# Moving the attention softmax's row scores, segment maxima and row ends from SBUF scratch into PSUM banks 1, 2 and 3

A Trainium2 kernel in raw Bass, reviewed for correctness before it was run.

## The reference

~~~python
import numpy as np
import jax
import jax.numpy as jnp
def _softmax(x, axis=-1):
    return jax.nn.softmax(x, axis=axis)
def _gelu(x):
    return jax.nn.gelu(x, approximate=True)
def _silu(x):
    return jax.nn.silu(x)
def _sigmoid(x):
    return jax.nn.sigmoid(x)
def _layernorm(x, axis=-1, eps=1e-05):
    m = jnp.mean(x, axis=axis, keepdims=True)
    v = jnp.var(x, axis=axis, keepdims=True)
    return (x - m) / jnp.sqrt(v + eps)
def _scatter_add(tgt, idx, src, axis=0):
    return tgt.at[idx].add(src)
def _segment_sum(src, seg, n):
    return jax.ops.segment_sum(src, seg, n)
kernel_name = 'mk_gnn_preln_d4_gnn_r8_cc646c'
def setup_inputs(seed: int=0):
    np.random.seed(seed)
    _w = jnp.asarray
    def _rec_inputs():
        import jax
        import jax.numpy as jnp
        _gk = jax.random.key(seed)
        x = -0.0003713 + 1 * jax.random.normal(jax.random.fold_in(_gk, 1), (6250, 128), jnp.float32)
        _s = jax.random.randint(jax.random.fold_in(_gk, 2), (100000,), 0, 6250, jnp.int32)
        _d = jax.random.randint(jax.random.fold_in(_gk, 3), (100000,), 0, 6250, jnp.int32)
        _loop = jnp.arange(6250, dtype=jnp.int32)
        src = jnp.concatenate([_s, _d, _loop])
        dst = jnp.concatenate([_d, _s, _loop])
        _o = jnp.argsort(dst, stable=True)
        src = src[_o]
        dst = dst[_o]
        edge_attr_48 = 5.93493e-05 + 1.00006 * jax.random.normal(jax.random.fold_in(_gk, 13), (206250, 48), jnp.float32)
        return (x, src, dst, edge_attr_48)
    x, src, dst, edge_attr_48 = _rec_inputs()
    def _L0_gnn_setup():
        import jax, jax.numpy as jnp
        import numpy as np
        N_NODES = 12500
        N_EDGES = 200000
        D_IN = 128
        D_OUT = 128
        key = jax.random.key(seed)
        k1, k2, k3, k4, k5 = jax.random.split(key, 5)
        feat = jax.random.normal(k1, (N_NODES, D_IN), dtype=jnp.float32)
        src = jax.random.randint(k2, (N_EDGES,), 0, N_NODES, dtype=jnp.int32)
        dst = jax.random.randint(k3, (N_EDGES,), 0, N_NODES, dtype=jnp.int32)
        w_self = jax.random.normal(k4, (D_IN, D_OUT), dtype=jnp.float32) / np.sqrt(D_IN).astype(np.float32)
        w_neigh = jax.random.normal(k5, (D_IN, D_OUT), dtype=jnp.float32) / np.sqrt(D_IN).astype(np.float32)
        b_neigh = jnp.zeros((D_OUT,), dtype=jnp.float32)
        return {'feat': feat, 'w_self': w_self, 'w_neigh': w_neigh, 'b_neigh': b_neigh, 'src': src, 'dst': dst}
    _L0_gnn_all = _L0_gnn_setup()
    _L0_gnn_in = {k: v for k, v in _L0_gnn_all.items() if k in ('w_self', 'w_neigh', 'b_neigh')}
    del _L0_gnn_all
    def _L1_gnn_setup():
        import jax, jax.numpy as jnp
        import numpy as np
        N = 6250
        E = 75000
        D = 128
        G = 8
        EPS = 1e-05
        key = jax.random.key(seed)
        ks = jax.random.split(key, 8)
        x = jax.random.normal(ks[0], (N, D), dtype=jnp.float32)
        edge_index = jax.random.randint(ks[1], (2, E), 0, N)
        batch = jnp.sort(jax.random.randint(ks[2], (N,), 0, G))
        s = 1.0 / np.sqrt(D)
        Wl = jax.random.normal(ks[3], (D, D), dtype=jnp.float32) * s
        bl = jax.random.normal(ks[4], (D,), dtype=jnp.float32) * s
        Wr = jax.random.normal(ks[5], (D, D), dtype=jnp.float32) * s
        return {'x': x, 'edge_index': edge_index, 'batch': batch, 'num_graphs': G, 'Wl': Wl, 'bl': bl, 'Wr': Wr, 'gn_weight': jnp.ones((D,), jnp.float32), 'gn_bias': jnp.zeros((D,), jnp.float32), 'mean_scale': jnp.ones((D,), jnp.float32)}
    _L1_gnn_all = _L1_gnn_setup()
    _L1_gnn_in = {k: v for k, v in _L1_gnn_all.items() if k in ('Wl', 'bl', 'Wr', 'gn_weight', 'gn_bias', 'mean_scale')}
    del _L1_gnn_all
    def _L2_gnn_setup():
        import jax, jax.numpy as jnp
        import numpy as np
        N, E, D = (6250, 78125, 128)
        L, H, C = (3, 4, 32)
        NEG_SLOPE = 0.2
        def _gat_layer(x, src, dst, W_i, a_src_i, a_dst_i, b_i):
            n = x.shape[0]
            h = (x @ W_i).reshape(n, H, C)
            es = jnp.einsum('nhc,hc->nh', h, a_src_i)
            ed = jnp.einsum('nhc,hc->nh', h, a_dst_i)
            e = es[src] + ed[dst]
            e = jnp.where(e > 0, e, NEG_SLOPE * e)
            m = jax.ops.segment_max(e, dst, num_segments=n)
            p = jnp.exp(e - m[dst])
            denom = jax.ops.segment_sum(p, dst, num_segments=n)
            alpha = p / denom[dst]
            msg = alpha[:, :, None] * h[src]
            out = jax.ops.segment_sum(msg, dst, num_segments=n)
            return out.reshape(n, H * C) + b_i
        key = jax.random.key(seed)
        ks = jax.random.split(key, 6)
        x = jax.random.normal(ks[0], (N, D), dtype=jnp.float32)
        edge_index = jax.random.randint(ks[1], (2, E), 0, N, dtype=jnp.int32)
        W = jax.random.normal(ks[2], (L, D, H * C), dtype=jnp.float32) * 0.1
        att_src = jax.random.normal(ks[3], (L, H, C), dtype=jnp.float32) * 0.1
        att_dst = jax.random.normal(ks[4], (L, H, C), dtype=jnp.float32) * 0.1
        bias = jnp.zeros((L, H * C), dtype=jnp.float32)
        return {'x': x, 'edge_index': edge_index, 'W': W, 'att_src': att_src, 'att_dst': att_dst, 'bias': bias}
    _L2_gnn_all = _L2_gnn_setup()
    _L2_gnn_in = {k: v for k, v in _L2_gnn_all.items() if k in ('W', 'att_src', 'att_dst', 'bias')}
    del _L2_gnn_all
    def _L3_gnn_setup():
        import jax, jax.numpy as jnp
        import numpy as np
        N, E, NODE_D, EDGE_D, GLOB_D, HID, B = (12500, 200000, 128, 48, 16, 256, 64)
        key = jax.random.key(seed)
        ks = jax.random.split(key, 9)
        x = jax.random.normal(ks[0], (N, NODE_D), dtype=jnp.float32)
        edge_index = jax.random.randint(ks[1], (2, E), 0, N, dtype=jnp.int32)
        edge_attr = jax.random.normal(ks[2], (E, EDGE_D), dtype=jnp.float32)
        u = jax.random.normal(ks[3], (B, GLOB_D), dtype=jnp.float32)
        batch = jnp.sort(jax.random.randint(ks[4], (N,), 0, B, dtype=jnp.int32))
        in_dim = NODE_D + 3 * EDGE_D + GLOB_D
        s1 = 1.0 / np.sqrt(in_dim)
        s2 = 1.0 / np.sqrt(HID)
        W1 = jax.random.uniform(ks[5], (in_dim, HID), jnp.float32, -s1, s1)
        b1 = jax.random.uniform(ks[6], (HID,), jnp.float32, -s1, s1)
        W2 = jax.random.uniform(ks[7], (HID, NODE_D), jnp.float32, -s2, s2)
        b2 = jax.random.uniform(ks[8], (NODE_D,), jnp.float32, -s2, s2)
        return {'x': x, 'edge_index': edge_index, 'edge_attr': edge_attr, 'u': u, 'batch': batch, 'W1': W1, 'b1': b1, 'W2': W2, 'b2': b2}
    _L3_gnn_all = _L3_gnn_setup()
    _L3_gnn_in = {k: v for k, v in _L3_gnn_all.items() if k in ('u', 'W1', 'b1', 'W2', 'b2')}
    del _L3_gnn_all
    return {'x': x, 'src': src, 'dst': dst, 'edge_attr_48': edge_attr_48, 'L0_gnn_w_self': _L0_gnn_in['w_self'], 'L0_gnn_w_neigh': _L0_gnn_in['w_neigh'], 'L0_gnn_b_neigh': _L0_gnn_in['b_neigh'], 'L1_gnn_Wl': _L1_gnn_in['Wl'], 'L1_gnn_bl': _L1_gnn_in['bl'], 'L1_gnn_Wr': _L1_gnn_in['Wr'], 'L1_gnn_gn_weight': _L1_gnn_in['gn_weight'], 'L1_gnn_gn_bias': _L1_gnn_in['gn_bias'], 'L1_gnn_mean_scale': _L1_gnn_in['mean_scale'], 'L2_gnn_W': _L2_gnn_in['W'], 'L2_gnn_att_src': _L2_gnn_in['att_src'], 'L2_gnn_att_dst': _L2_gnn_in['att_dst'], 'L2_gnn_bias': _L2_gnn_in['bias'], 'L3_gnn_u': _L3_gnn_in['u'], 'L3_gnn_W1': _L3_gnn_in['W1'], 'L3_gnn_b1': _L3_gnn_in['b1'], 'L3_gnn_W2': _L3_gnn_in['W2'], 'L3_gnn_b2': _L3_gnn_in['b2']}
def reference(x, src, dst, edge_attr_48, L0_gnn_w_self, L0_gnn_w_neigh, L0_gnn_b_neigh, L1_gnn_Wl, L1_gnn_bl, L1_gnn_Wr, L1_gnn_gn_weight, L1_gnn_gn_bias, L1_gnn_mean_scale, L2_gnn_W, L2_gnn_att_src, L2_gnn_att_dst, L2_gnn_bias, L3_gnn_u, L3_gnn_W1, L3_gnn_b1, L3_gnn_W2, L3_gnn_b2):
    import jax
    import jax.numpy as jnp
    def _L0_gnn_ref(feat, w_self, w_neigh, b_neigh, src, dst):
        import jax, jax.numpy as jnp
        import numpy as np
        N_NODES = 12500
        N_EDGES = 200000
        D_IN = 128
        D_OUT = 128
        n = feat.shape[0]
        msg_sum = jax.ops.segment_sum(feat[src], dst, num_segments=n)
        deg = jax.ops.segment_sum(jnp.ones_like(dst, dtype=feat.dtype), dst, num_segments=n)
        h_neigh = msg_sum / jnp.maximum(deg, 1.0)[:, None]
        return feat @ w_self + h_neigh @ w_neigh + b_neigh
    def _L1_gnn_ref(x, edge_index, batch, num_graphs, Wl, bl, Wr, gn_weight, gn_bias, mean_scale):
        import jax, jax.numpy as jnp
        import numpy as np
        N = 6250
        E = 75000
        D = 128
        G = 8
        EPS = 1e-05
        n = x.shape[0]
        src, dst = (edge_index[0], edge_index[1])
        ones_e = jnp.ones(src.shape[0], dtype=x.dtype)
        deg = jax.ops.segment_sum(ones_e, dst, num_segments=n)
        agg = jax.ops.segment_sum(x[src], dst, num_segments=n)
        agg = agg / jnp.maximum(deg, 1.0)[:, None]
        f = agg @ Wl.T + bl + x @ Wr.T
        f = jax.nn.gelu(f, approximate=False)
        ones_n = jnp.ones(n, dtype=x.dtype)
        cnt = jax.ops.segment_sum(ones_n, batch, num_segments=num_graphs)[:, None]
        mean = jax.ops.segment_sum(f, batch, num_segments=num_graphs) / cnt
        out = f - mean_scale * mean[batch]
        var = jax.ops.segment_sum(out * out, batch, num_segments=num_graphs) / cnt
        out = out / jnp.sqrt(var[batch] + EPS) * gn_weight + gn_bias
        return out + x
    def _L2_gnn_ref(x, edge_index, W, att_src, att_dst, bias):
        import jax, jax.numpy as jnp
        import numpy as np
        N, E, D = (6250, 78125, 128)
        L, H, C = (3, 4, 32)
        NEG_SLOPE = 0.2
        def _gat_layer(x, src, dst, W_i, a_src_i, a_dst_i, b_i):
            n = x.shape[0]
            h = (x @ W_i).reshape(n, H, C)
            es = jnp.einsum('nhc,hc->nh', h, a_src_i)
            ed = jnp.einsum('nhc,hc->nh', h, a_dst_i)
            e = es[src] + ed[dst]
            e = jnp.where(e > 0, e, NEG_SLOPE * e)
            m = jax.ops.segment_max(e, dst, num_segments=n)
            p = jnp.exp(e - m[dst])
            denom = jax.ops.segment_sum(p, dst, num_segments=n)
            alpha = p / denom[dst]
            msg = alpha[:, :, None] * h[src]
            out = jax.ops.segment_sum(msg, dst, num_segments=n)
            return out.reshape(n, H * C) + b_i
        n = x.shape[0]
        loops = jnp.arange(n, dtype=edge_index.dtype)
        src = jnp.concatenate([edge_index[0], loops])
        dst = jnp.concatenate([edge_index[1], loops])
        for i in range(L):
            x = jax.nn.elu(_gat_layer(x, src, dst, W[i], att_src[i], att_dst[i], bias[i]))
        return x
    def _L3_gnn_ref(x, edge_index, edge_attr, u, batch, W1, b1, W2, b2):
        import jax, jax.numpy as jnp
        import numpy as np
        N, E, NODE_D, EDGE_D, GLOB_D, HID, B = (12500, 200000, 128, 48, 16, 256, 64)
        col = edge_index[1]
        n = x.shape[0]
        out1 = jax.ops.segment_sum(edge_attr, col, num_segments=n)
        mx = jax.ops.segment_max(edge_attr, col, num_segments=n)
        cnt = jax.ops.segment_sum(jnp.ones((edge_attr.shape[0],), edge_attr.dtype), col, num_segments=n)
        has = (cnt > 0)[:, None]
        out2 = jnp.where(has, mx, 0.0)
        out3 = out1 / jnp.maximum(cnt, 1.0)[:, None]
        feat = jnp.concatenate([x, out1, out2, out3, u[batch]], axis=1)
        h = jax.nn.relu(feat @ W1 + b1)
        out = h @ W2 + b2
        return out + x
    edge_index = jnp.stack([src, dst])
    batch0 = jnp.zeros((6250,), jnp.int32)
    h = jnp.maximum(_layernorm(x, axis=-1), 0.0)
    x = x + _L0_gnn_ref(h, L0_gnn_w_self, L0_gnn_w_neigh, L0_gnn_b_neigh, src, dst)
    h = jnp.maximum(_layernorm(x, axis=-1), 0.0)
    x = x + _L1_gnn_ref(h, edge_index, batch0, 8, L1_gnn_Wl, L1_gnn_bl, L1_gnn_Wr, L1_gnn_gn_weight, L1_gnn_gn_bias, L1_gnn_mean_scale)
    h = jnp.maximum(_layernorm(x, axis=-1), 0.0)
    x = x + _L2_gnn_ref(h, edge_index, L2_gnn_W, L2_gnn_att_src, L2_gnn_att_dst, L2_gnn_bias)
    h = jnp.maximum(_layernorm(x, axis=-1), 0.0)
    x = x + _L3_gnn_ref(h, edge_index, edge_attr_48, L3_gnn_u, batch0, L3_gnn_W1, L3_gnn_b1, L3_gnn_W2, L3_gnn_b2)
    return x
_drawn_inputs = setup_inputs
def setup_inputs(seed=0):
    import zlib
    import numpy as np
    out = dict(_drawn_inputs(seed))
    spreads = {'L0_gnn_b_neigh': (0.0, 0.1),
     'L1_gnn_gn_weight': (1.0, 0.2),
     'L1_gnn_gn_bias': (0.0, 0.1),
     'L1_gnn_mean_scale': (1.0, 0.2),
     'L2_gnn_bias': (0.0, 0.1)}
    factors = {'L2_gnn_att_src': 3.822,
     'L2_gnn_att_dst': 8.0,
     'L3_gnn_u': 2.984,
     'L3_gnn_b1': 8.0,
     'L3_gnn_b2': 4.444}
    for name, (base, spread) in spreads.items():
        noise = np.random.default_rng([zlib.crc32(name.encode()), seed]).standard_normal(out[name].shape)
        drawn = base * np.exp(spread * noise) if base else spread * noise
        out[name] = jnp.asarray(drawn.astype(out[name].dtype))
    for name, factor in factors.items():
        out[name] = (out[name] * factor).astype(out[name].dtype)
    return out
~~~

## The kernel before

This version passed the check below.

Parts that the change does not touch are left out, as marked.

~~~python
from collections import namedtuple
from contextlib import ExitStack
import concourse.bass as bass
from concourse import mybir
P = 128
D = 128
HEADS = 4
HC = D // HEADS
HW = HC + 1
AW = HEADS * HW
ROW = AW + HEADS
TW = ROW + HEADS
LAYERS = 3
EA = 48
UD = 16
HID = 256
ROUND = 8
GROUP = 32
TG = 7
SD_W = 2 * P + 4
EPS = 1e-5
SLOPE = 0.2
PARTS = 3
LEAD = 8
BATCH = 4
SCAN_CHUNKS = 4
SCAN = SCAN_CHUNKS * P
STATS_LAYERS = 2
SUB = 2
SUB_SHIFT = 1
UNIT = 16 // SUB
RING = 4 * UNIT
CELL_GROUP = 128 // SUB
PAIR = 2
BUFS = 4
PW = 3 * D + 2
EDGE_START = -4.0e37
FAR = -1.0e30
EDGE_FAR = -3.0e38
F32 = mybir.dt.float32
I32 = mybir.dt.int32
BF16 = mybir.dt.bfloat16
ALU = mybir.AluOpType
ACT = mybir.ActivationFunctionType
AX = mybir.AxisListType
DVE_E = mybir.EngineType.DVE
PE_E = mybir.EngineType.PE
BOUNDED = "tile indices are clamped to the last tile when the table is made"
Geometry = namedtuple("Geometry", "nodes edges tiles chunks slots blocks rows groups cell_blocks")
def geometry(nodes, edges):
    tiles = -(-nodes // (P * TG)) * TG
    chunks = -(-edges // P)
    slots = -(-(chunks + tiles - 1) // (2 * GROUP)) * 2 * GROUP
    blocks = slots // P if slots % P == 0 else slots // P + 1
    cell_blocks = -(-(chunks + tiles * P // SUB - 1) // P)
    return Geometry(nodes=nodes, edges=edges, tiles=tiles, chunks=chunks, slots=slots,
                    blocks=blocks, rows=blocks * P, groups=slots // GROUP, cell_blocks=cell_blocks)
def build_graph_network(nc, g, a, out):
    NT, NS, NB, NR, NG = g.tiles, g.slots, g.blocks, g.rows, g.groups
    NTG = NT // TG
    KB = g.cell_blocks
    CELL_SLOTS = KB * P // CELL_GROUP
    CG = -(-(g.chunks + NT * P // SUB - 1) // CELL_GROUP)
    PER_BLOCK = P // CELL_GROUP
    CELLS = NT * SUB
    BW = CELLS * CELL_GROUP
    FREE = 1
    STEPS = GROUP // BATCH + 1
    NBATCH = GROUP // BATCH
    FREE_REGIONS = 1 + FREE
    table = nc.dram_tensor("row_table", [NT * P, ROW], F32).ap()
    edge_cells = nc.dram_tensor("edge_cells", [NR, 2 * P], F32).ap()
    cell_rows = nc.dram_tensor("cell_rows", [CG, P, BW], BF16).ap()
    change_rows = nc.dram_tensor("change_rows", [NR, P + 1], F32).ap()
    dst_rows = nc.dram_tensor("dst_rows", [NR + GROUP, P], BF16).ap()
    MASK_ROWS = NB + 1
    slot_masks = nc.dram_tensor("slot_masks", [3, MASK_ROWS * P + 1], F32).ap()
    segment_flags = nc.dram_tensor("segment_flags", [2, NR * P], BF16).ap()
    x_saved = nc.dram_tensor("x_saved", [NT * P, D], F32).ap()
    edge_stats = nc.dram_tensor("edge_stats", [NR * P, 2 * EA], F32).ap()
    with ExitStack() as ctx:
        def sb(name, shape, dt=F32):
            return ctx.enter_context(nc.sbuf_tensor(name, shape, dt))
        def sem(name):
            return ctx.enter_context(nc.semaphore(name))
        def sems(stage, names):
            return namedtuple(stage, names)(*[sem(f"{stage}_{n}") for n in names.split()])
        ctx.enter_context(nc.allow_non_contiguous_dma(reason="tables of indices, a few KB"))
        bank = ctx.enter_context(nc.psum_tensor("bank", [P, 8, 512], F32))
        SCRATCH = 6 * TG * D + max(3 * TG * EA, TG * D)
        DENSE = NT * PW // 2 + 1 + BUFS * BW // 2 + RING * (P + CELLS) // 2 + 2 * P + D + 2
        ARENA = max(NT * ROW + 2 * GROUP * ROW + GROUP * P + SCRATCH, DENSE)
        arena = sb("arena", [P, ARENA])
        taken = [0]
        def carve(size):
            taken[0] += size
            return arena[:, taken[0] - size:taken[0]]
        x_mem = sb("x_mem", [P, max(NT * D, P * KB + 2 * CELL_GROUP)])
        X = x_mem[:, 0:NT * D].rearrange("p (t d) -> p t d", d=D)
        H = carve(NT * ROW).rearrange("p (t w) -> p t w", w=ROW)
        acc = sb("acc", [P, NT * ROW])
        dst_local = sb("dst_local", [P, NR + 2 * GROUP])
        src_of = sb("src_of", [P, NR + 2 * GROUP])
        last_edge = sb("last_edge", [P, NR + 2 * GROUP], BF16)
        offsets = sb("offsets", [64, NR + 2 * GROUP], I32)
        dst_score = sb("dst_score", [P, NT * HEADS])
        dst_parts = sb("dst_parts", [P, NT * PARTS * HEADS], BF16)
        gathered = carve(2 * GROUP * ROW).rearrange("p (k w) -> p k w", w=ROW)
        pick = carve(GROUP * P).rearrange("p (k e) -> p k e", e=P)
# ... lines 110 to 118 left out
        KEYS = max(2 * P, CELLS * PAIR)
# ... lines 120 to 133 left out
        w2 = sb("w2", [P, 2, D])
        bias_row = sb("bias_row", [PARTS, D])
        bias_parts = sb("bias_parts", [PARTS, D], BF16)
        part_ones = sb("part_ones", [PARTS, P], BF16)
        node_bias = sb("node_bias", [P, 2, D])
        att_bias = sb("att_bias", [PARTS, LAYERS, D])
        w_tab = sb("w_tab", [D, LAYERS, TW])
        tab_bias = sb("tab_bias", [PARTS, LAYERS, TW], BF16)
        norm_par = sb("norm_par", [P, 3, D])
        u0 = sb("u0", [UD, 1])
        b1 = sb("b1", [P, 2])
        WEIGHTS = 2 * LAYERS * HEADS + 18 + LAYERS
        GW = TG * D
        scratch_mem = carve(SCRATCH)
        def over(start, parts, *shape):
            size = 1
            for n in shape:
                size *= n
            v = scratch_mem[0:parts, start:start + size]
            return v.rearrange("p (a b) -> p a b", a=shape[0]) if len(shape) == 2 else v
        xc, sq, xn, tr_a, tr_b = (over(n * GW, P, TG, D) for n in range(5))
        tr_c = over(5 * GW, EA, TG, P)
        cat = over(6 * GW, P, TG, 3 * EA)
        tr_d, tr_e = (over(n * GW, P, TG, D) for n in (5, 6))
        att_part = scratch_mem[0:PARTS, 0:PARTS * LAYERS * D // 2].bitcast(BF16).rearrange(
            "p (m n d) -> p m n d", m=PARTS, n=LAYERS)
        att_own = over(2 * GW, PARTS, LAYERS, D)
        bias_own = over(2 * GW + LAYERS * D, PARTS, D)
        bias_part = scratch_mem[0:PARTS, PARTS * LAYERS * D // 2:PARTS * (LAYERS + 1) * D // 2].bitcast(BF16).rearrange(
            "p (m d) -> p m d", m=PARTS)
        turned_own, turned_mean = (tr_a, tr_d), (tr_b, tr_e)
        ln_stats = sb("ln_stats", [P, TG, 6])
        ln_mean_var = sb("ln_mean_var", [P, TG, 2])
        ln_root = sb("ln_root", [P, 2, TG])
        ln_coef = sb("ln_coef", [P, 2, TG])
        rest = sb("rest", [P, TG, HEADS])
        minus_one = sb("minus_one", [P, 1])
        minus_part = sb("minus_part", [P, 1])
        ea_in = x_mem[0:2 * EA, 0:2 * SCAN].rearrange("p (b e) -> p b e", b=2)
        ea_max = x_mem[0:2 * EA, 2 * SCAN:3 * SCAN]
        ea_sum = x_mem[0:2 * EA, 3 * SCAN:4 * SCAN]
        ea_flag = x_mem[0:2 * EA, 4 * SCAN:6 * SCAN].bitcast(BF16).rearrange("p (b m e) -> p b m e", b=2, m=2)
        ea_out = x_mem[:, 6 * SCAN:6 * SCAN + 4 * SCAN_CHUNKS * 2 * EA].rearrange(
            "p (b s c w) -> p b s c w", b=2, s=2, c=SCAN_CHUNKS)
        ea_now = bank[0:2 * EA, 0, 0:SCAN]
        half_of = sb("half_of", [2, 2 * EA], BF16)
        bound = sb("bound", [P, 2], I32)
        bound_f = sb("bound_f", [P, 4])
        on_bound = sb("on_bound", [P, 2, NT])
        carry_diag = sb("carry_diag", [EA, 2 * EA])
        carry_row = sb("carry_row", [P, 2 * EA])
        start_flag = over(0, GROUP, 2, HEADS * P)
        end_flag = over(1024, GROUP, 2, HEADS * P)
        seg_f = over(2048, GROUP, 512)
        seg_m = over(2560, GROUP, 512)
        score_rows = over(3072, GROUP, HEADS * P)
        raw, score = (over(3584 + n * P, P, HEADS, GROUP) for n in range(2))
        row_ends = over(3840, GROUP, 2 * GROUP)
        cross_rows = over(3840 + 2 * GROUP, GROUP, 2 * GROUP)
        prob = bank[:, 1, 0:HEADS * GROUP].rearrange("p (h s) -> p h s", h=HEADS)
        masks = sb("masks", [HEADS, 2, 3, GROUP + 1])
        carry_f = sb("carry_f", [HEADS, GROUP + 1])
        carry_b = sb("carry_b", [HEADS, GROUP + 1])
        cross = sb("cross", [GROUP, 2, GROUP])
        pick_t = scratch_mem[:, 3968:3968 + GROUP * P // 2].bitcast(BF16).rearrange("p (k e) -> p k e", k=GROUP)
        log_scale = sb("log_scale", [1, HEADS])
        old_scale = sb("old_scale", [P, HEADS])
        acc_f = acc[:, :]
        big = gathered[:, :, :].rearrange("p a b -> p (a b)")
        at = 2 * NB * P
        sd_row = big[:, at:at + NB * SD_W].bitcast(I32).rearrange("p (k c) -> p k c", k=NB)
        dst_row = big[:, at + NB * SD_W:at + NB * (SD_W + P + 1)].rearrange("p (k c) -> p k c", k=NB)
        def part(n):
            return big[:, n * NB * P:(n + 1) * NB * P]
        src_now, edge_now, edge_before = (part(n).bitcast(I32).rearrange("p (k c) -> p k c", k=NB) for n in (2, 3, 4))
        edge_cmp = part(1).bitcast(I32).rearrange("p (k c) -> p k c", k=NB)
        sel = part(0)[:, 0:4 * P].rearrange("p (r q) -> p r q", r=4)
        pick_f = pick[:, :, :].rearrange("p a b -> p (a b)")
        cells = pick_f[:, 0:2 * NB * P].rearrange("p (k c) -> p k c", k=NB)
        src_row, is_last = (pick_f[:, n * NB * P:(n + 1) * NB * P].rearrange("p (k c) -> p k c", k=NB) for n in (0, 1))
        flag_a, flag_b = (scratch_mem[:, 5 * GW + n * NB * P // 2:5 * GW + (n + 1) * NB * P // 2].bitcast(BF16)
                          .rearrange("p (k c) -> p k c", k=NB) for n in range(2))
        change = scratch_mem[:, 0:NB * (P + 1)].rearrange("p (k c) -> p k c", k=NB)
        half = NB * (P + 1) + P
        dst_bf = scratch_mem[:, half:half + NB * P // 2].bitcast(BF16).rearrange("p (k c) -> p k c", k=NB)
        dst_tail = scratch_mem[0:GROUP, half + NB * P // 2:half + (NB + 1) * P // 2].bitcast(BF16)
        tile_cols = over(half + (NB + 1) * P // 2, P, NB, 33)
        w_turned = over(4 * GW, P, LAYERS, P)
        cell_now = [acc_f[:, n * NB * P:(n + 1) * NB * P].bitcast(I32).rearrange("p (k c) -> p k c", k=NB)
                    for n in range(2)]
        hot_lo = acc_f[:, 0:2 * NB * P].rearrange("p (k c) -> p k c", c=P)
        hot_hi = acc_f[:, 2 * NB * P:2 * NB * P + NB * (KB + NB)].rearrange("p (k c) -> p k c", k=NB)
# ... lines 226 to 253 left out
        X_LAST = big[:, 0:NT * D].rearrange("p (t d) -> p t d", d=D)
        x_last_flat = big[:, 0:NT * D]
        EARLY = GROUP * ROW // D
# ... lines 257 to 263 left out
        SLOTS = KB + NB
# ... lines 265 to 267 left out
        merge_at, merge_hi, merge_lo = (merge[:, n, :, :] for n in range(3))
        win = over(4 * GW + LAYERS * P, P, 4, PER_BLOCK * KB).rearrange("p n (r k) -> p n r k", r=PER_BLOCK)
        chunk_idx = sb("chunk_idx", [P, SLOTS], I32)
        int_tmp = sb("int_tmp", [P, 2, NB], I32)
        win_i = over(4 * GW + LAYERS * P + 4 * PER_BLOCK * KB, P, PER_BLOCK * KB).bitcast(I32)
        sub_at = sb("sub_at", [P, 5])
        iota_i = over(GW, P, KEYS).bitcast(I32)
        quad = over(GW + 4 * P, P, P + 1)
        quad_i = over(GW + 6 * P - 16, P, P + 1).bitcast(I32)
        line_i = over(2 * GW + P, P, KEYS).bitcast(I32)
        iota_s = sb("iota_s", [P, 1 + KB], I32)
        acc_t = acc[:, :].rearrange("p (t w) -> p t w", w=ROW)
        parts_t = dst_parts[:, :].rearrange("p (t m h) -> p t m h", m=PARTS, h=HEADS)
        score_t = dst_score[:, :].rearrange("p (t h) -> p t h", h=HEADS)
        def flat(b):
# ... lines 283 to 300 left out
                          "split turned copied_a copied_b edge_flags flags_stored changes changes_stored "
                          "w_made w_kept shifts_made masks_ready masks_turned masks_kept masks_stored "
                          "x_again")
        d0 = sems("d0", "begun made cells kept moved0 moved1 moved2 moved3 summed folded joined added keyed")
        d1 = sems("d1", "summed folded joined added")
        tick = sem("pool_tick")
        pe_tick = sem("tensor_tick")
        dve_tick = sem("vector_tick")
        act_tick = sem("scalar_tick")
        table_stored = sem("table_stored")
        ln = sems("ln", "var root coef normed")
        tab = sems("tab", "turned copied product rows parts")
        n1 = sems("n1", "degrees inverted prefixed cleared scaled turned copied product taken joined")
        n2 = sems("n2", "scaled turned copied product gelu joined gathered_sums colsum centred squares "
                        "summed colvar colroot norm_ready x_done bias_split")
        n3 = sems("n3", "scored weights weighed summed joined elu next turned copied hidden relu "
                        "product added stats_gathered stored")
        st = sems("stats", "x_kept loaded0 loaded1 placed scanned turned copied stored0 stored1 carried "
                           "carry_spread bound_loaded joined x_back")
        att = sems("att", "staged picked rows_loaded turned dst_scored summed added flags0 flags1 "
                          "scored shifted prob "
                          "log_scale scale_rows scale weighted used")
        att_gathered = [[sem(f"att{n}_gathered{b}") for b in range(2)] for n in range(LAYERS)]
        cells_moved = [d0.moved0, d0.moved1, d0.moved2, d0.moved3]
        CB = CG // BUFS
        LEFT = CG % BUFS
        UNITS = CELL_GROUP // UNIT
        BLOCKS_AT_ONCE = BUFS // PER_BLOCK
        assert CG <= CELL_SLOTS and KB % (BUFS // PER_BLOCK) == 0 and NT % (UNITS - 1) == 0
        SECOND = NT // (UNITS - 1)
        st_loaded = [st.loaded0, st.loaded1]
        st_stored = [st.stored0, st.stored1]
        att_flags = [att.flags0, att.flags1]
        RNG = GROUP // ROUND
        SCALE_AT = P
        def region(k):
            return bank[:, 4 + k % (2 * BATCH) // 2, k % 2 * ROW:(k % 2 + 1) * ROW]
        SCANS = NR // (2 * SCAN_CHUNKS)
        SCANS_PER_GROUP = SCANS // (STATS_LAYERS * NG)
        assert SCANS_PER_GROUP * STATS_LAYERS * NG == SCANS and SCANS_PER_GROUP == 2
        EH = NR * P // 2
        PAIRS = NG // 2
        QG = GROUP // 4
        LAST_REAL = g.chunks + NT - 1 - (NG - 1) * GROUP
        assert 0 < LAST_REAL <= GROUP and g.nodes < NT * P
        block = ctx.enter_context(nc.Block())
        def each_group(steps):
            for i in range(-max(by for _, by in steps), NTG):
                for step, by in steps:
                    if 0 <= i + by < NTG:
                        step(i + by)
        def cell_groups(eng, rounds, step):
            with eng.Fori(0, rounds) as it:
                for f in range(BUFS):
                    step(it, f)
        def stored_cells(f):
            return CB + (1 if f < LEFT else 0)
        def over_groups(eng, steps):
            def run(i):
                for step, by in steps:
                    if not isinstance(i, int) or 0 <= i + by < NTG:
                        step(i + by)
            ahead = max(by for _, by in steps)
            for i in range(-ahead, 0):
                run(i)
            if NTG > ahead:
                with eng.Fori(0, NTG - ahead) as i:
                    run(i)
            for i in range(max(NTG - ahead, 0), NTG):
                run(i)
        @block.sync
        def _(sp):
# ... lines 373 to 390 left out
            for dst, src in ((w_self[:, :], a["w_self"]), (w_neigh[:, :], a["w_neigh"]),
# ... lines 392 to 397 left out
                             (w2[:, :, :], a["w2"].rearrange("(m k) n -> k m n", k=P)),
                             (bias_row[:, :], a["b_l"].unsqueeze(0).to_broadcast([PARTS, D])),
                             (node_bias[:, 0, :], a["b_neigh"].unsqueeze(0).to_broadcast([P, D])),
                             (node_bias[:, 1, :], a["b2"].unsqueeze(0).to_broadcast([P, D])),
# ... lines 402 to 408 left out
            for n in range(LAYERS):
                sp.dma_start(att_bias[:, n, :], a["att_bias"][n, :].unsqueeze(0).to_broadcast([PARTS, D])
                             ).then_inc(pre.weights_loaded, 16)
                weights += 1
# ... lines 413 to 474 left out
            def load_flags(slot, b):
                for view, col in ((start_flag, 0), (end_flag, 1)):
                    sp.dma_start(view[:, b, :].rearrange("s (h e) -> s h e", h=HEADS),
                                 change_rows[bass.ds(slot, GROUP), col:col + P].unsqueeze(1)
# ... lines 479 to 523 left out
        def _(pool):
# ... lines 525 to 564 left out
            with pool.Fori(0, NTG) as i:
                scale_sums(n2, i)
                x_group = X[:, bass.ds(i * TG, TG), :]
                for m in range(PARTS):
                    pool.tensor_tensor(x_group, x_group, Hp[:, bass.ds(i * TG, TG), m * D:(m + 1) * D], ALU.add)
                    pool.drain()
# ... lines 571 to 603 left out
        def _(act):
# ... lines 605 to 734 left out
            for n in range(LAYERS):
# ... lines 736 to 747 left out
                def act_exps(head, b):
                    act.wait_ge(att.shifted, head + 1)
                    nc.scalar.activation(prob, score[:, :, :], ACT.Exp).then_inc(att.prob, 1)
                    act.wait_ge(att.scale_rows, head + 1)
                    nc.scalar.activation(old_scale[:, :], bank[:, 3, SCALE_AT:SCALE_AT + HEADS], ACT.Exp
                                         ).then_inc(att.scale, 1)
                def act_group(it, b, head, ahead):
# ... lines 755 to 822 left out
        def _(pe):
# ... lines 824 to 927 left out
            def turn_two(s, i):
                if i:
                    pe.wait_ge(s.copied, 2 * i)
                for t in range(TG):
                    for m in range(PARTS):
                        mm = pe.matmul(cols(0, t), Hp[:, bass.ds(i * TG + t, 1), m * D:(m + 1) * D]
                                       .rearrange("p o d -> p (o d)"), ident_bf[:, :],
                                       start=m == 0, stop=m == PARTS - 1)
                mm.then_inc(s.turned, 1)
                pe.wait_ge(s.scaled, i + 1)
# ... lines 938 to 1002 left out
            for n in range(LAYERS):
                def score_quarter(j, slot):
                    _, at = nc.values_load_multi_w_load_instructions(
                        offsets[32:33, bass.ds(slot + 4 * j, 4)], engines=[PE_E], min_val=0,
                        max_val=(NT - 1) * PARTS * HEADS, skip_runtime_bounds_check_because=BOUNDED)
                    for k in range(4 * j, 4 * j + 4):
                        mm = pe.matmul(bank[:, 2, k * PARTS * HEADS:(k + 1) * PARTS * HEADS], pick_t[:, k, :],
                                       dst_parts[:, bass.ds(at[k % 4], PARTS * HEADS)], start=True, stop=True)
                    if j == QG - 1:
                        mm.then_inc(att.dst_scored, 1)
# ... lines 1013 to 1031 left out
                def spread_scale(head):
                    pe.wait_ge(att.picked, head * RNG + 1)
                    pe.wait_ge(att.used, head + 1)
                    pe.matmul(bank[:, 3, SCALE_AT:SCALE_AT + HEADS], pick[0:1, 0, :], log_scale[:, :],
                              start=True, stop=True).then_inc(att.scale_rows, 1)
                def score_some(first, last, slot, turned):
# ... lines 1038 to 1052 left out
                def pe_group(it, b, head, ahead):
                    g = it * 2 + b
                    G = n * NG + g
# ... lines 1056 to 1116 left out
        def _(dve):
# ... lines 1118 to 1279 left out
            then()
            dve.memset(change[:, :, 0:1], FAR)
            dve.memset(change[:, :, P:P + 1], FAR)
            dve.tensor_scalar(change[:, :, 1:P], is_last[:, :, 0:P - 1], FAR, None, ALU.mult).then_inc(pre.changes, 1)
            tile_of = step_of[:, KB:SLOTS]
            dve.tensor_scalar(tile_of, tile_of, float(NT - 1), None, ALU.min)
# ... lines 1286 to 1300 left out
            dve.tensor_scalar(offsets[0:1, 0:NR], rows_b[0:1, 0:NR], float(ROW), None, ALU.mult)
            dve.tensor_scalar(offsets[32:33, 0:NR], rows_b[32:33, 0:NR], float(PARTS * HEADS), None, ALU.mult
                              ).then_inc(pre.copied_b, 1)
            dve.wait_ge(pre.changes_stored, 16)
# ... lines 1305 to 1321 left out
            def fold(group, b, summed, width):
                dve.tensor_scalar(place[:, :], col256[:, :], rel_node[:, bass.ds(group, 1)], None, ALU.is_equal)
                dve.wait_ge(summed[0], summed[1])
                done = dve.tensor_reduce(folded[:, 0:D], bank[:, 4 + b, 0:3 * D].rearrange("p (m f) -> p f m", m=PARTS),
                                         AX.X, ALU.add)
                if width > D:
# ... lines 1328 to 1414 left out
            dve.reciprocal(inv_degree, inv_degree).then_inc(n1.inverted, 1)
            for m in range(PARTS):
                if m:
                    dve.tensor_tensor(bias_row[:, :], bias_row[:, :], bias_part[:, m - 1, :], ALU.subtract)
                    then()
                    dve.tensor_copy(bias_part[:, m, :], bias_row[:, :])
                    then()
                dve.scalar_tensor_tensor(out=bias_own[:, :], in0=bias_part[:, m, :], scalar=ident[0:PARTS, m:m + 1],
                                         in1=bias_own[:, :], op0=ALU.mult, op1=ALU.add)
                then()
# ... lines 1425 to 1427 left out
            dve.tensor_copy(w_tab[:, :, 0:AW].rearrange("k n (h c) -> k n h c", h=HEADS)[:, :, :, 0:HC],
                            w_att[:, :, :].rearrange("k n (h c) -> k n h c", h=HEADS))
            for m in range(PARTS):
                if m:
                    dve.tensor_tensor(att_bias[:, :, :], att_bias[:, :, :], att_part[:, m - 1, :, :], ALU.subtract)
                    then()
                dve.tensor_copy(att_part[:, m, :, :], att_bias[:, :, :])
                then()
                dve.scalar_tensor_tensor(out=att_own[:, :, :], in0=att_part[:, m, :, :], scalar=ident[0:PARTS, m:m + 1],
                                         in1=att_own[:, :, :], op0=ALU.mult, op1=ALU.add)
                then()
# ... lines 1439 to 1461 left out
            dve.sem_inc(d1.added, 1)
            dve.tensor_scalar(no_edge_far, has_edge, 1.0, -FAR, ALU.subtract, ALU.mult)
            dve.wait_ge(n1.prefixed, 3)
            dve.tensor_copy(real_node, bank[:, 7, 64:64 + NT])
# ... lines 1466 to 1485 left out
            dve.tensor_copy(prev_ends[:, :, :], ends_before)
            dve.memset(mask_cols[:, :, :], FAR)
            then()
            same, single, single_before, through, back_through = (merge[:, n // 2, n % 2, :] for n in range(5))
# ... lines 1490 to 1498 left out
            for m, joined in enumerate((same, through, back_through)):
                done = dve.tensor_scalar(mask_cols[:, m, 0:NB], joined, 1.0, -FAR, ALU.subtract, ALU.mult)
            done.then_inc(pre.masks_ready, 1)
            then()
# ... lines 1503 to 1563 left out
            dve.wait_ge(n2.colsum, 2)
            dve.tensor_scalar(tr_b[:, 1, :], bank[:, 7, 0:D], 1.0 / g.nodes, EPS, ALU.mult, ALU.add
                              ).then_inc(n2.colvar, 1)
            dve.wait_ge(n2.colroot, 1)
            dve.reciprocal(tr_b[:, 1, :], tr_b[:, 3, :])
            then()
            dve.tensor_tensor(tr_b[:, 0, :], tr_b[:, 1, :], norm_par[:, 0, :], ALU.mult).then_inc(n2.norm_ready, 1)
            then()
            def table_parts(k, i):
                dve.wait_ge(tab.rows, k * NTG + i + 1 + FREE)
                dve.sem_inc(dve_tick, 1)
                mine = score_t[:, i * TG:(i + 1) * TG, :]
                dve.tensor_copy(parts_t[:, i * TG:(i + 1) * TG, 0, :], mine)
                for part_no in range(1, PARTS):
                    then()
                    dve.tensor_tensor(rest[:, :, :], mine if part_no == 1 else rest[:, :, :],
                                      parts_t[:, i * TG:(i + 1) * TG, part_no - 1, :], ALU.subtract)
                    then()
                    done = dve.tensor_copy(parts_t[:, i * TG:(i + 1) * TG, part_no, :], rest[:, :, :])
                done.then_inc(tab.parts, 1)
            def normed(i):
                dve.wait_ge(n2.x_done, i + 1)
                dve.sem_inc(dve_tick, 1)
                norm_var(i)
            each_group(((normed, 2), (lambda i: norm_coef(i, 2 * NTG), 2), (lambda i: table_parts(0, i), 0)))
            dve.wait_ge(tab.rows, NTG + FREE)
            dve.memset(acc[:, :], 0.0)
            dve.memset(cross[:, :, :], 0.0)
            dve.memset(log_scale[:, :], 0.0)
            dve.wait_ge(st.x_kept, 16)
            dve.memset(ea_max[:, SCAN - 1:SCAN], EDGE_START)
            dve.memset(ea_sum[:, SCAN - 1:SCAN], 0.0).then_inc(st.scanned, FREE)
            then()
            edp = bank[:, 2, 0:GROUP * PARTS * HEADS].rearrange("p (s m h) -> p h s m", m=PARTS, h=HEADS)
            back = raw
            score_rows_h, seg_f_h, seg_m_h = (v.rearrange("s (h e) -> s h e", h=HEADS) for v in (score_rows, seg_f, seg_m))
            for n in range(LAYERS):
                if n:
                    dve.memset(acc[:, :], 0.0)
                dve.memset(carry_f[:, :], FAR)
                dve.memset(carry_b[:, :], FAR)
                def group_rows(b):
                    return gathered[:, b * GROUP:(b + 1) * GROUP, :]
                def score_edges(head, b, use):
                    dve.wait_ge(att.dst_scored, head + 1)
                    dve.sem_inc(dve_tick, 1)
                    dve.tensor_reduce(raw[:, :, :], edp, AX.X, ALU.add)
                    then()
                    rows_short = GROUP - LAST_REAL if use * 2 + b == NG - 1 else 0
                    dve.wait_ge(att_gathered[n][b], 16 * (GROUP + use * GROUP - rows_short))
                    dve.sem_inc(dve_tick, 1)
                    dve.tensor_tensor(raw[:, :, :], raw[:, :, :],
                                      group_rows(b)[:, :, AW:ROW].rearrange("p s h -> p h s"), ALU.add)
                    then()
                    dve.scalar_tensor_tensor(out=score[:, :, :], in0=raw[:, :, :], scalar=SLOPE,
                                             in1=raw[:, :, :], op0=ALU.mult, op1=ALU.max
                                             ).then_inc(att.scored, 1)
                def turn_scores():
                    then()
                    for q in range(P // GROUP):
                        dve.transpose(score_rows_h[:, :, q * GROUP:(q + 1) * GROUP],
                                      score[q * GROUP:(q + 1) * GROUP, :, :])
                    then()
                def first_scans(b, use):
                    dve.wait_ge(att_flags[b], 48 * (n * PAIRS + 1) + use * 48)
                    dve.tensor_tensor_scan(seg_f, start_flag[:, b, :], score_rows, FAR, ALU.add, ALU.max)
                    dve.tensor_tensor_scan(seg_m[:, ::-1], end_flag[:, b, ::-1], score_rows[:, ::-1], FAR,
                                           ALU.add, ALU.max)
                    then()
                    dve.transpose(row_ends[:, 0:GROUP],
                                  seg_f_h.rearrange("s h e -> s e h")[:, ::-1, :][:, 0:GROUP // HEADS, :])
                    dve.transpose(row_ends[:, GROUP:2 * GROUP],
                                  seg_m_h.rearrange("s h e -> s e h")[:, 0:GROUP // HEADS, :])
                    then()
                def carries(b):
                    dve.tensor_tensor_scan(carry_f[:, 1:GROUP + 1], masks[:, b, 1, 0:GROUP],
                                           row_ends[0:HEADS, 0:GROUP], carry_f[:, 0:1], ALU.add, ALU.max)
                    dve.tensor_tensor_scan(carry_b[:, 0:GROUP][:, ::-1], masks[:, b, 2, 0:GROUP][:, ::-1],
                                           row_ends[0:HEADS, GROUP:2 * GROUP][:, ::-1], FAR, ALU.add, ALU.max)
                    then()
                    dve.tensor_tensor(cross[0:HEADS, 0, :], carry_f[:, 0:GROUP], masks[:, b, 0, 0:GROUP], ALU.add)
                    dve.tensor_tensor(cross[0:HEADS, 1, :], carry_b[:, 1:GROUP + 1], masks[:, b, 0, 1:GROUP + 1],
                                      ALU.add)
                    then()
                    dve.tensor_copy(carry_f[:, 0:1], carry_f[:, GROUP:GROUP + 1])
                    dve.transpose(cross_rows, cross[:, :, :].rearrange("p m s -> p (m s)"))
                    then()
                def last_scans(b):
                    dve.tensor_tensor(score_rows[:, 0::P], score_rows[:, 0::P], cross_rows[:, 0:HEADS], ALU.max)
                    then()
                    dve.tensor_tensor(score_rows[:, P - 1::P], score_rows[:, P - 1::P], cross_rows[:, GROUP:GROUP + HEADS], ALU.max)
                    then()
                    dve.tensor_tensor_scan(score_rows, start_flag[:, b, :], score_rows, FAR, ALU.add, ALU.max)
                    then()
                    dve.tensor_tensor_scan(seg_m[:, ::-1], end_flag[:, b, ::-1], score_rows[:, ::-1], FAR,
                                           ALU.add, ALU.max)
                def turn_maxima():
                    then()
                    for q in range(P // GROUP):
                        dve.transpose(back[q * GROUP:(q + 1) * GROUP, :, :],
                                      seg_m_h[:, :, q * GROUP:(q + 1) * GROUP])
                    then()
                def shift_scores(b, slot):
                    dve.tensor_tensor(score[:, :, :], score[:, :, :], back, ALU.subtract
                                      ).then_inc(att.shifted, 1)
                    dve.tensor_tensor(log_scale[:, :], cross_rows[0:1, 0:HEADS],
                                      back[0:1, :, 0], ALU.subtract
                                      ).then_inc(att.log_scale, 1)
                    dve.tensor_tensor(group_rows(b)[:, :, AW:ROW].rearrange("p s h -> p h s"), back,
                                      last_edge[:, bass.ds(slot, GROUP)].unsqueeze(1)
                                      .to_broadcast([P, HEADS, GROUP]), ALU.mult).then_inc(att.used, 1)
                def rescale(G, slot):
                    _, at = nc.values_load_multi_w_load_instructions(
                        offsets[0:1, bass.ds(slot, 1)], engines=[DVE_E], min_val=0, max_val=(NT - 1) * ROW,
                        skip_runtime_bounds_check_because=BOUNDED)
                    then()
                    dve.wait_ge(att.scale, G + 1)
                    first = acc[:, bass.ds(at[0], AW)].rearrange("p (h c) -> p h c", h=HEADS)
                    dve.tensor_tensor(first, first, old_scale[:, :].unsqueeze(2).to_broadcast([P, HEADS, HW]),
                                      ALU.mult).then_inc(att.added, 1)
                    dve.wait_ge(att.prob, G + 1)
                tile_at = [None] * BATCH
                def weigh(G, b, m):
                    batch_rows = group_rows(b)[:, m * BATCH:(m + 1) * BATCH, 0:AW].rearrange("p s (h c) -> p s h c", h=HEADS)
                    dve.tensor_tensor(batch_rows, batch_rows,
                                      prob[:, :, m * BATCH:(m + 1) * BATCH].rearrange("p h s -> p s h").unsqueeze(3)
                                      .to_broadcast([P, BATCH, HEADS, HW]), ALU.mult).then_inc(att.weighted, 1)
                def add_batch(G, slot, m):
                    _, at = nc.values_load_multi_w_load_instructions(
                        offsets[0:1, bass.ds(slot + m * BATCH, BATCH)], engines=[DVE_E], min_val=0,
                        max_val=(NT - 1) * ROW, skip_runtime_bounds_check_because=BOUNDED)
                    dve.wait_ge(att.summed, (G + 2) * NBATCH + m + 1)
                    dve.sem_inc(dve_tick, 1)
                    for k in range(BATCH):
                        row = acc[:, bass.ds(at[k], ROW)]
# ... lines 1699 to 1701 left out
                def dve_group(it, b, head, ahead):
                    g = it * 2 + b
                    G = n * NG + g
# ... lines 1705 to 1831 left out
_ARGS = ["x", "chunks", "dst_line", "edge_attr", "w_self", "w_neigh", "b_neigh", "w_l", "w_r", "b_l", "gn_weight",
         "gn_bias", "mean_scale", "w_att", "att_src", "att_dst", "att_bias", "u", "w1", "b1", "w2", "b2"]
def kernel(x, src, dst, edge_attr_48, L0_gnn_w_self, L0_gnn_w_neigh, L0_gnn_b_neigh, L1_gnn_Wl, L1_gnn_bl,
# ... lines 1835 to 1862 left out
    for name in _ARGS:
        v = np.ascontiguousarray(arrays[name])
        feeds[f"in_{name}"] = v
        aps[name] = nc.dram_tensor(f"in_{name}", v.shape, mybir.dt.from_np(v.dtype), kind="ExternalInput").ap()
    out = nc.dram_tensor("out_x", (g.tiles * P, D), F32, kind="ExternalOutput").ap()
# ... lines 1868 to 1871 left out
~~~

## The change

The segment-maximum part of the graph attention keeps its transposed scores, its broadcast maxima and its row ends in PSUM columns of banks 1, 2 and 3. Each Vector instruction that reads one of these three then has at most one SBUF tensor input, which should reduce contention with GpSimd for the shared SBUF port. The last backward scan now runs in place on `score_rows`, so `seg_m` is needed only for the first pass. `back` gets storage of its own instead of sharing `raw`.

~~~diff
--- before.py
+++ after.py
@@ -67,8 +67,9 @@
     FREE = 1
     STEPS = GROUP // BATCH + 1
     NBATCH = GROUP // BATCH
     FREE_REGIONS = 1 + FREE
+    SCALE_AT, ENDS_AT = P, GROUP * PARTS * HEADS
     table = nc.dram_tensor("row_table", [NT * P, ROW], F32).ap()
     edge_cells = nc.dram_tensor("edge_cells", [NR, 2 * P], F32).ap()
     cell_rows = nc.dram_tensor("cell_rows", [CG, P, BW], BF16).ap()
     change_rows = nc.dram_tensor("change_rows", [NR, P + 1], F32).ap()
@@ -185,11 +186,12 @@
         start_flag = over(0, GROUP, 2, HEADS * P)
         end_flag = over(1024, GROUP, 2, HEADS * P)
         seg_f = over(2048, GROUP, 512)
         seg_m = over(2560, GROUP, 512)
-        score_rows = over(3072, GROUP, HEADS * P)
+        score_rows = bank[0:GROUP, 3, :]
         raw, score = (over(3584 + n * P, P, HEADS, GROUP) for n in range(2))
-        row_ends = over(3840, GROUP, 2 * GROUP)
+        back = bank[:, 1, P:2 * P].rearrange("p (h s) -> p h s", h=HEADS)
+        row_ends = bank[0:GROUP, 2, ENDS_AT:ENDS_AT + 2 * GROUP]
         cross_rows = over(3840 + 2 * GROUP, GROUP, 2 * GROUP)
         prob = bank[:, 1, 0:HEADS * GROUP].rearrange("p (h s) -> p h s", h=HEADS)
         masks = sb("masks", [HEADS, 2, 3, GROUP + 1])
         carry_f = sb("carry_f", [HEADS, GROUP + 1])
@@ -331,9 +333,8 @@
         st_loaded = [st.loaded0, st.loaded1]
         st_stored = [st.stored0, st.stored1]
         att_flags = [att.flags0, att.flags1]
         RNG = GROUP // ROUND
-        SCALE_AT = P
         def region(k):
             return bank[:, 4 + k % (2 * BATCH) // 2, k % 2 * ROW:(k % 2 + 1) * ROW]
         SCANS = NR // (2 * SCAN_CHUNKS)
         SCANS_PER_GROUP = SCANS // (STATS_LAYERS * NG)
@@ -1594,9 +1595,8 @@
             dve.memset(ea_max[:, SCAN - 1:SCAN], EDGE_START)
             dve.memset(ea_sum[:, SCAN - 1:SCAN], 0.0).then_inc(st.scanned, FREE)
             then()
             edp = bank[:, 2, 0:GROUP * PARTS * HEADS].rearrange("p (s m h) -> p h s m", m=PARTS, h=HEADS)
-            back = raw
             score_rows_h, seg_f_h, seg_m_h = (v.rearrange("s (h e) -> s h e", h=HEADS) for v in (score_rows, seg_f, seg_m))
             for n in range(LAYERS):
                 if n:
                     dve.memset(acc[:, :], 0.0)
@@ -1654,15 +1654,15 @@
                     dve.tensor_tensor(score_rows[:, P - 1::P], score_rows[:, P - 1::P], cross_rows[:, GROUP:GROUP + HEADS], ALU.max)
                     then()
                     dve.tensor_tensor_scan(score_rows, start_flag[:, b, :], score_rows, FAR, ALU.add, ALU.max)
                     then()
-                    dve.tensor_tensor_scan(seg_m[:, ::-1], end_flag[:, b, ::-1], score_rows[:, ::-1], FAR,
+                    dve.tensor_tensor_scan(score_rows[:, ::-1], end_flag[:, b, ::-1], score_rows[:, ::-1], FAR,
                                            ALU.add, ALU.max)
                 def turn_maxima():
                     then()
                     for q in range(P // GROUP):
                         dve.transpose(back[q * GROUP:(q + 1) * GROUP, :, :],
-                                      seg_m_h[:, :, q * GROUP:(q + 1) * GROUP])
+                                      score_rows_h[:, :, q * GROUP:(q + 1) * GROUP])
                     then()
                 def shift_scores(b, slot):
                     dve.tensor_tensor(score[:, :, :], score[:, :, :], back, ALU.subtract
                                       ).then_inc(att.shifted, 1)
~~~

## The check

The check is the build for the chip, then a run in the instruction-level simulator with its race detector on. The run must end, and the outputs must be finite and agree with the reference within bounds. The ways it can end:

A. it passes
B. a data race: two accesses to the same memory (SBUF, PSUM or DRAM) that nothing orders, a PSUM bank conflict among them
C. a semaphore race: a wait that different increments can meet, or an increment or clear that is not ordered with a wait and can change what the wait sees
D. deadlock or hang: instructions wait on each other for ever, whether the build finds the cycle, the simulator stops, or the run times out
E. NaN or inf turns up in an output or on the way
F. wrong values: finite, but they differ from the reference by more than the check allows
G. a read of memory that was never written or still holds another tile's data, or an access out of bounds
H. the build refuses the kernel: no space, an operand or instruction that the hardware rules do not allow, or a check of the builder such as low-precision accumulation
I. the chip stops the program with an error

## The review, before the run

**Layout.** All three views fit.
- `score_rows` is 32 partitions by 512 columns, the whole of bank 3 in quadrant 0.
- `back` is bank 1, columns 128 to 255, beside `prob` in columns 0 to 127.
- `row_ends` is bank 2, columns 384 to 447. It starts where the destination scores end, since 32·3·4 = 384.

The shapes match the old views, so the rearranges, `[:, ::-1]`, `0::P` and `back[0:1, :, 0]` remain valid.

**Operand rules.** Each changed Vector instruction has at most one PSUM tensor input.
- The scans pair `start_flag`, `end_flag` or `masks` (SBUF) with `score_rows` or `row_ends`.
- The three operations in `shift_scores` pair `back` with `score`, `cross_rows` and `last_edge`.
- All PSUM writes are fp32.
- Transposing into PSUM is new in these lines and carries a small build risk.

**Values.** The final backward scan reads and writes `score_rows` in the same order, element by element, as the forward in-place scan already did. `turn_maxima` now reads `score_rows_h`, which matches. `seg_m_h` is still written before `first_scans` transposes it. Every element of `score_rows`, `back` and the used part of `row_ends` is written before it is read. The `then()` calls cover Vector read-after-write.

**Bank 3.** `spread_scale` writes columns 128 to 131 on all partitions, inside `score_rows`.
- It waits for `att.used, head + 1`, which follows the last read of `score_rows`.
- ScalarE reads those columns and raises `att.scale`.
- `rescale` waits for `att.scale, G + 1`.

This is sound if `rescale` precedes the next `turn_scores`. The body of `dve_group` is not shown, so that is likely rather than proven.

**Bank 2.** TensorE's `score_quarter` writes columns 0 to 383 on all partitions. The Vector engine now writes and reads `row_ends` after `att.scored`. The next scoring must therefore wait past `carries`. If `spread_scale(head)` precedes that scoring in TensorE's program, its wait on `att.used` supplies the order. The bodies of `score_some` and `pe_group` are also missing.

**Bank 1 deserves the least trust.** `shift_scores` issues three reads of `back`, but the first already signals `att.shifted`:

`dve.tensor_tensor(score[:, :, :], score[:, :, :], back, ALU.subtract).then_inc(att.shifted, 1)`

ScalarE waits only for that signal:

`act.wait_ge(att.shifted, head + 1)` then `nc.scalar.activation(prob, score[:, :, :], ACT.Exp)`

The activation writes bank 1, columns 0 to 127, on all 128 partitions. Meanwhile the Vector engine still has two reads of bank 1 to do:
- the `log_scale` subtraction reads partition 0;
- the multiply into `group_rows(b)[:, :, AW:ROW]` reads all 128 partitions, 128 columns each.

Only that multiply raises `att.used`, and `act_exps` waits for no such signal before its first `Exp`. Nothing orders the ScalarE write against these reads, in any of the groups of any layer.

The bytes are disjoint, but the bank and all four quadrants are shared. The Trainium skill's page "PSUM — Partial Sum Buffer" says that two engines in one bank and quadrant collide even at disjoint columns, ScalarE with VectorE included. Before the change `back` was `raw` in SBUF, so the early signal was harmless. `prob`, the destination scores and the scale row each sat in a separate bank, and `region` puts alternate batches in different banks.

**Semaphore counts.** No increment or wait changed, so a new deadlock or semaphore race is unlikely.

The main way to pass is that the detector ignores disjoint columns of one bank.

A 0.25, B 0.63, C 0.01, D 0.01, E 0.01, F 0.03, G 0.02, H 0.03, I 0.01

Forecast: B

## The result

The version failed with a data race.

~~~text
PsumBankConflict: PSUM bank conflict (core 0): DVE WRITE(bank) and the earlier PE WRITE(bank) both use PSUM bank 2, partitions 0-31, and nothing orders them: the earlier instruction is PE instruction #13574 and engine DVE is only synchronized with PE instructions through #13562. Two engines may not access one 2048-byte PSUM bank within the same 32-partition quadrant at the same time, reads included and whether or not their bytes overlap (here partitions 0-127 on PE and 0-31 on DVE): the bank is one single-ported RAM per partition and the hardware does not arbitrate. On trn2 the NEFF runs to completion and NRT reports TRAINIUM_NC_ERROR_TYPE_PSUM_COLLISION (NRT_EXEC_COMPLETED_WITH_ERR, code 1004), a colliding read can return corrupted data and a colliding Activation or DVE write is mostly dropped; measured for every pairing of a PE write, an Activation read or write and a DVE read or write in one block, clean across quadrants and across banks. Order the two with a semaphore wait, or put them on different banks. (neuron-cc's scheduler fences such pairs, in a pass concourse does not run; Tile serializes the accesses to each PSUM bank.)
Prior Instruction I-36397 :  PE Matmult out=[dt.float32@bank_set+1156:[[4096, 128], [1, 12]]] in=[dt.bfloat16@dst_parts_set:R[PE_tmp_36395][[588, 128], [1, 12]], dt.bfloat16@arena_set+48272:[[52008, 128], [1, 128]]] start_tensor_calc=True stop_tensor_calc=True tile_size=(128, 128) tile_position=(0, 0) 
Current Instruction I-85958 : DVE StreamTranspose out=[dt.float32@bank_set+1408:[[4096, 32], [1, 32]]] in=[dt.float32@arena_set+21639:[[26004, 32], [-1, 8], [128, 4]]] 
~~~

## The repair

A later version passed the same check. Against the failing version:

~~~diff
--- before.py
+++ after.py
@@ -62,19 +62,19 @@
     CELL_SLOTS = KB * P // CELL_GROUP
     CG = -(-(g.chunks + NT * P // SUB - 1) // CELL_GROUP)
     PER_BLOCK = P // CELL_GROUP
     CELLS = NT * SUB
     BW = CELLS * CELL_GROUP
     FREE = 1
     STEPS = GROUP // BATCH + 1
     NBATCH = GROUP // BATCH
     FREE_REGIONS = 1 + FREE
-    SCALE_AT, ENDS_AT = P, GROUP * PARTS * HEADS
+    SCALE_AT = P
     table = nc.dram_tensor("row_table", [NT * P, ROW], F32).ap()
     edge_cells = nc.dram_tensor("edge_cells", [NR, 2 * P], F32).ap()
     cell_rows = nc.dram_tensor("cell_rows", [CG, P, BW], BF16).ap()
     change_rows = nc.dram_tensor("change_rows", [NR, P + 1], F32).ap()
     dst_rows = nc.dram_tensor("dst_rows", [NR + GROUP, P], BF16).ap()
     MASK_ROWS = NB + 1
     slot_masks = nc.dram_tensor("slot_masks", [3, MASK_ROWS * P + 1], F32).ap()
     segment_flags = nc.dram_tensor("segment_flags", [2, NR * P], BF16).ap()
     x_saved = nc.dram_tensor("x_saved", [NT * P, D], F32).ap()
@@ -183,20 +183,20 @@
         on_bound = sb("on_bound", [P, 2, NT])
         carry_diag = sb("carry_diag", [EA, 2 * EA])
         carry_row = sb("carry_row", [P, 2 * EA])
         start_flag = over(0, GROUP, 2, HEADS * P)
         end_flag = over(1024, GROUP, 2, HEADS * P)
         seg_f = over(2048, GROUP, 512)
         seg_m = over(2560, GROUP, 512)
         score_rows = bank[0:GROUP, 3, :]
         raw, score = (over(3584 + n * P, P, HEADS, GROUP) for n in range(2))
-        back = bank[:, 1, P:2 * P].rearrange("p (h s) -> p h s", h=HEADS)
-        row_ends = bank[0:GROUP, 2, ENDS_AT:ENDS_AT + 2 * GROUP]
+        back = bank[:, 3, 0:P].rearrange("p (h s) -> p h s", h=HEADS)
+        row_ends = over(3840, GROUP, 2 * GROUP)
         cross_rows = over(3840 + 2 * GROUP, GROUP, 2 * GROUP)
         prob = bank[:, 1, 0:HEADS * GROUP].rearrange("p (h s) -> p h s", h=HEADS)
         masks = sb("masks", [HEADS, 2, 3, GROUP + 1])
         carry_f = sb("carry_f", [HEADS, GROUP + 1])
         carry_b = sb("carry_b", [HEADS, GROUP + 1])
         cross = sb("cross", [GROUP, 2, GROUP])
         pick_t = scratch_mem[:, 3968:3968 + GROUP * P // 2].bitcast(BF16).rearrange("p (k e) -> p k e", k=GROUP)
         log_scale = sb("log_scale", [1, HEADS])
         old_scale = sb("old_scale", [P, HEADS])
@@ -1649,25 +1649,25 @@
                     dve.transpose(cross_rows, cross[:, :, :].rearrange("p m s -> p (m s)"))
                     then()
                 def last_scans(b):
                     dve.tensor_tensor(score_rows[:, 0::P], score_rows[:, 0::P], cross_rows[:, 0:HEADS], ALU.max)
                     then()
                     dve.tensor_tensor(score_rows[:, P - 1::P], score_rows[:, P - 1::P], cross_rows[:, GROUP:GROUP + HEADS], ALU.max)
                     then()
                     dve.tensor_tensor_scan(score_rows, start_flag[:, b, :], score_rows, FAR, ALU.add, ALU.max)
                     then()
-                    dve.tensor_tensor_scan(score_rows[:, ::-1], end_flag[:, b, ::-1], score_rows[:, ::-1], FAR,
+                    dve.tensor_tensor_scan(seg_m[:, ::-1], end_flag[:, b, ::-1], score_rows[:, ::-1], FAR,
                                            ALU.add, ALU.max)
                 def turn_maxima():
                     then()
                     for q in range(P // GROUP):
                         dve.transpose(back[q * GROUP:(q + 1) * GROUP, :, :],
-                                      score_rows_h[:, :, q * GROUP:(q + 1) * GROUP])
+                                      seg_m_h[:, :, q * GROUP:(q + 1) * GROUP])
                     then()
                 def shift_scores(b, slot):
                     dve.tensor_tensor(score[:, :, :], score[:, :, :], back, ALU.subtract
                                       ).then_inc(att.shifted, 1)
                     dve.tensor_tensor(log_scale[:, :], cross_rows[0:1, 0:HEADS],
                                       back[0:1, :, 0], ALU.subtract
                                       ).then_inc(att.log_scale, 1)
                     dve.tensor_tensor(group_rows(b)[:, :, AW:ROW].rearrange("p s h -> p h s"), back,
                                       last_edge[:, bass.ds(slot, GROUP)].unsqueeze(1)
~~~

## Which parts matter

Each of these was run through the same check:

- only the part of the repair at lines 1658 to 1658 (from `dve.tensor_tensor_scan(score_rows[:, ::-1], end_flag[:, b, ::-1], scor`) of the failing version: failed with a data race, as before
- only the part of the repair at lines 1664 to 1664 (from `score_rows_h[:, :, q * GROUP:(q + 1) * GROUP])`) of the failing version: failed with a data race, as before
- the repair without its part at lines 71 to 71 (from `SCALE_AT, ENDS_AT = P, GROUP * PARTS * HEADS`) of the failing version: passed the check
- the repair without its part at lines 1658 to 1658 (from `dve.tensor_tensor_scan(score_rows[:, ::-1], end_flag[:, b, ::-1], scor`) of the failing version: gave wrong values ("output 0 (6250, 128): relative error 2.208e-02 (under 2e-2 is asked for); farthest at (518, 88): 1.2031519412994385 for 1.5351957082748413")

## Why

The reported fault is the new home of `row_ends`:

`row_ends = bank[0:GROUP, 2, ENDS_AT:ENDS_AT + 2 * GROUP]`

Bank 2 already takes TensorE's destination scores.

**Reading the message.** `bank` holds 8·512 = 4096 columns per partition.
- The Vector output at 1408 is 2·512 + 384, which is bank 2 at `ENDS_AT` = 32·3·4. Its source runs backwards over 8 columns in 4 blocks 128 apart. This is the first transpose of `first_scans`, into `row_ends[:, 0:GROUP]` from reversed `seg_f_h`.
- The TensorE output at 1156 is 2·512 + 132, and 132 = 11·12. This is the matmul for k = 11, the last of quarter j = 2 in `score_quarter`.

The columns are disjoint: TensorE uses 0 to 383 and `row_ends` uses 384 to 447. The bank and partitions 0 to 31 are shared, and the rule goes by bank and quadrant.

**Why nothing orders them.** The matmul cannot belong to the group the Vector engine is working on. `score_edges` does `dve.wait_ge(att.dst_scored, head + 1)`, and that increment sits on the group's last matmul (k = 31), after k = 11 in TensorE order. It is therefore a scoring matmul of a later group.

The Vector engine reads bank 2 for `edp` in the first tensor instruction of `score_edges` and raises `att.scored` two tensor instructions later. Before the change, none of its printed accesses to bank 2 in that group came after this point, so TensorE could safely score the next group while the scans ran. The change adds accesses in `first_scans` (two transposes into `row_ends`) and in `carries` (two scans reading it), all after `att.scored`. The message confirms that TensorE had run ahead. The TensorE wait that permits it lies in lines left out.

**What the repair does.**
- `row_ends = over(3840, GROUP, 2 * GROUP)` returns the buffer to SBUF. The two sides of the reported pair then no longer share a bank. It is a cure, not a silencing. No run isolates this line.
- `back = bank[:, 3, 0:P]` moves `back` out of `prob`'s bank. In bank 1, `shift_scores` raised `att.shifted` on the first of three reads of `back`, and ScalarE then wrote `prob` in that bank. In bank 3, the TensorE write in `spread_scale` waits for `att.used`, which sits on the last read of `back`. Whether bank 1 would also have been reported is not run.
- The scan into `seg_m` and the transpose from `seg_m_h` go together and serve the values. With `back` in bank 3, columns 0 to 127, transposing from `score_rows_h` would overwrite head 0's maxima on partitions 0 to 31 at q = 0, before later q read them. Either line alone leaves the race. The repair without the scan line gives a relative error of 2.208e-02, because `seg_m_h` then still holds the first pass.
- Dropping `ENDS_AT` is tidying: the repair without it passes.

**Not settled.** The runs do not say which later group the matmul served, or whether restoring `row_ends` alone would pass. The second is not run.

## On a chip

Yes, where the two writes reach the bank at the same time. The Trainium skill's page "PSUM — Partial Sum Buffer" says such a pair raises `PSUM_COLLISION`, the run ends with status 1004, and the colliding VectorE write is mostly dropped. That would damage `row_ends` and the carried maxima. The page measured a TensorE write against a VectorE write at disjoint columns on one host only.

## The review in hindsight

The letter and the kind of fault were right: a PSUM bank conflict at disjoint columns. The deciding step was judging by bank and quadrant instead of by bytes.

The place was not the one reported. The review put least trust in bank 1, while the tool stopped first on bank 2. It had stated the right condition there: "The next scoring must therefore wait past `carries`." It then offered a comforting case, "If `spread_scale(head)` precedes that scoring in TensorE's program, its wait on `att.used` supplies the order", and noted that `score_some` and `pe_group` are missing. TensorE's actual order is in lines left out, so that could not be checked.

The printed lines did lean the other way. `.then_inc(att.scored, 1)` comes before `row_ends` is written and just after the last older read of bank 2. The signature `pe_group(it, b, head, ahead)` suggests work done ahead. Together they made bank 2 doubtful too, though the lines that decide it are not printed.

The bank 1 argument was neither confirmed nor refuted. The repair moves `back` to a bank whose next TensorE write waits for `att.used`, which fits that argument, but no run tests it alone.

## What to carry to other kernels

When a buffer moves from SBUF into spare columns of a PSUM bank, list every engine that touches that bank and 32-partition quadrant, because free columns do not mean a free bank. Then check that the signal releasing the bank to the other engine comes after the last access of the new tenant; a signal placed for the old tenant may fire too early. If the new place overlaps a buffer that is still being read, the two have to be kept apart; and when that source moves, its write and its read have to move together, since the partial repair that moved only the read gave wrong values.
